# A change to a kernel

A Trainium2 kernel in raw Bass. Each change is traced through the code before it is run; then its result is given, and at the end why.

## The inputs

From the reference program:

~~~python
kernel_name = 'mk_gnn_resnorm_d1_gnn_r64_60270e'
_drawn_inputs = setup_inputs
def setup_inputs(seed: int=0):
    np.random.seed(seed)
    _w = jnp.asarray
    def _rec_inputs():
        import jax
        import jax.numpy as jnp
        _gk = jax.random.key(seed)
        x = -0.000202 + 1 * jax.random.normal(jax.random.fold_in(_gk, 1), (50000, 128), jnp.float32)
        src = jax.random.randint(jax.random.fold_in(_gk, 2), (12500,), 0, 50000, jnp.int32)
        dst = jnp.minimum((50000 * jax.random.uniform(jax.random.fold_in(_gk, 3), (12500,)) ** 2.0).astype(jnp.int32), 49999)
        _o = jnp.argsort(dst, stable=True)
        src = src[_o]
        dst = dst[_o]
        edge_attr_128 = -5.16925e-05 + 1.00005 * jax.random.normal(jax.random.fold_in(_gk, 11), (12500, 128), jnp.float32)
        return (x, src, dst, edge_attr_128)
    x, src, dst, edge_attr_128 = _rec_inputs()
    def _L0_gnn_setup():
        import jax, jax.numpy as jnp
        import numpy as np
        N_NODES = 50000
        N_EDGES = 12500
        X_DIM = 128
        HID = 128
        IN_CH = X_DIM + HID
        OUT_CH = 128
        key = jax.random.key(seed)
        ks = jax.random.split(key, 10)
        x = jax.random.normal(ks[0], (N_NODES, X_DIM), dtype=jnp.float32)
        edge_index = jax.random.randint(ks[1], (2, N_EDGES), 0, N_NODES, dtype=jnp.int64)
        edge_attr = jax.random.normal(ks[2], (N_EDGES, HID), dtype=jnp.float32)
        def lin(k, fan_in, fan_out):
            k1, k2 = jax.random.split(k)
            bound = 1.0 / np.sqrt(fan_in)
            W = jax.random.uniform(k1, (fan_in, fan_out), minval=-bound, maxval=bound, dtype=jnp.float32)
            b = jax.random.uniform(k2, (fan_out,), minval=-bound, maxval=bound, dtype=jnp.float32)
            return (W, b)
        W0, b0 = lin(ks[3], IN_CH, HID)
        W2, b2 = lin(ks[4], HID, HID)
        W3, b3 = lin(ks[5], HID, OUT_CH)
        return {'x': x, 'edge_index': edge_index, 'edge_attr': edge_attr, 'W0': W0, 'b0': b0, 'W2': W2, 'b2': b2, 'W3': W3, 'b3': b3}
    _L0_gnn_all = _L0_gnn_setup()
    _L0_gnn_in = {k: v for k, v in _L0_gnn_all.items() if k in ('W0', 'b0', 'W2', 'b2', 'W3', 'b3')}
    del _L0_gnn_all
    return {'x': x, 'src': src, 'dst': dst, 'edge_attr_128': edge_attr_128, 'L0_gnn_W0': _L0_gnn_in['W0'], 'L0_gnn_b0': _L0_gnn_in['b0'], 'L0_gnn_W2': _L0_gnn_in['W2'], 'L0_gnn_b2': _L0_gnn_in['b2'], 'L0_gnn_W3': _L0_gnn_in['W3'], 'L0_gnn_b3': _L0_gnn_in['b3']}
def setup_inputs(seed=0):
    import zlib
    import numpy as np
    out = dict(_drawn_inputs(seed))
    spreads = {}
    factors = {'L0_gnn_b0': 5.114}
    for name, (base, spread) in spreads.items():
        noise = np.random.default_rng([zlib.crc32(name.encode()), seed]).standard_normal(out[name].shape)
        drawn = base * np.exp(spread * noise) if base else spread * noise
        out[name] = jnp.asarray(drawn.astype(out[name].dtype))
    for name, factor in factors.items():
        out[name] = (out[name] * factor).astype(out[name].dtype)
    return out
~~~

## The kernel

This version passes the check below. Parts that the changes do not touch are left out, as marked.

~~~python
from contextlib import ExitStack
import concourse.bass as bass
from concourse import mybir
ALU = mybir.AluOpType
ACT = mybir.ActivationFunctionType
AX_X = mybir.AxisListType.X
F32 = mybir.dt.float32
BF16 = mybir.dt.bfloat16
I32 = mybir.dt.int32
P = 128
J = 4
EP = 125
DIG = 256
UNIT = 5
NPAY = 4
EPS = 1e-5
ROUND = 12582912.0
SKIP = 65536.0
def gnn_resnorm(nc, x, src, attr, W0, b0, W2, b2, W3, b3, key_rows, x_rows, out):
    N, F = x.shape
    E = src.shape[0]
    assert F == P and E % (EP * J) == 0 and N < DIG * DIG and N < SKIP
    EC = E // EP
    ROWS = J * P
    COLS = J * EP
    ND = -(-N // ROWS)
    NE = EC // J
    NI = ND + NE
    SLOTS = 4
    PASS = EC // UNIT
    LAG = 4
    STEPS = PASS + LAG
    HEAD = 4
    AT_PASS = (HEAD, HEAD + STEPS)
    AT_KEYS = HEAD + 2 * STEPS
    AT_SUMS = AT_KEYS + 4
    AT_GATHER = AT_SUMS + NE - 1
    KEY_PARTS = 5
    AHEAD = 2
    LOOP_GATHER = (ND - 1 - AHEAD - AT_GATHER) // 4
    MID = AT_GATHER + 4 * LOOP_GATHER
    GATHER_END = AT_GATHER + NE - 1
    AT_EDGES = -(-(ND + 5) // 4) * 4
    LOOP_EDGES = (NI - AHEAD - AT_EDGES) // 4
    STEPS_END = NI + 5
    HALF = 16
    BLOCK = P // HALF
    BLOCKS = -(-EC // BLOCK)
    assert PASS % 4 == 0 and LAG == 4 and (NE - 1) % 4 == 0 and EC % UNIT == 0 and HALF * HALF == DIG
    assert MID <= GATHER_END <= AT_EDGES and GATHER_END - NE + 1 + AHEAD < ND
    with ExitStack() as ctx:
        def sb(name, shape, dt=F32):
            return ctx.enter_context(nc.sbuf_tensor(name, shape, dt))
        def psum(name):
            return ctx.enter_context(nc.psum_tensor(name, [P, J * P], F32))
        def sem(name):
            return ctx.enter_context(nc.semaphore(name))
# ... lines 58 to 91 left out
        before = sb("before", [P, P], BF16)
# ... lines 93 to 98 left out
        with ExitStack() as sorting:
            def sb_sort(name, shape, dt=F32):
                return sorting.enter_context(nc.sbuf_tensor(name, shape, dt))
# ... lines 102 to 121 left out
        half_sum = sb("half_sum", [P, HALF])
        digit_sum = sb("digit_sum", [P, DIG])
        totals = sb("totals", [P, DIG])
        start = sb("start", [P, DIG])
        start_i = sb("start_i", [P, 3, DIG], I32)
        start_b = sb("start_b", [P, 2, 2, DIG], BF16)
        picked = sb("picked", [P, 2, DIG])
        pos = sb("pos", [P, EC])
        quot = sb("quot", [P, EC])
        pos_col = sb("pos_col", [P, EC])
        pos_row = sb("pos_row", [P, EC])
        key = sb("key", [P, EC + 1])
        key_i = sb("key_i", [P, EC], I32)
        edge_f = sb("edge_f", [P, EC])
        edge_i = sb("edge_i", [P, EC], I32)
        dup = sb("dup", [P, EC])
        target = sb("target", [P, EC])
        target_i = sb("target_i", [P, EC], I32)
        keyT = sb("keyT", [P, EP])
        keyB = sb("keyB", [P, E])
        attr_sb = sb("attr_sb", [P, SLOTS, J, P])
        same = sb("same", [P, 2 * J, EP])
        lastT = sb("lastT", [P, EC])
        last_w = sb("last_w", [P, P])
        carry = sb("carry", [P, 2, COLS])
        attr_idx = sb("attr_idx", [P, SLOTS, J], I32)
        x_idx = sb("x_idx", [P, SLOTS, J], I32)
        out_idx = sb("out_idx", [P, SLOTS, J], I32)
        xg_sb = sb("xg_sb", [P, 2, J * P])
        x_sb = sb("x_sb", [P, SLOTS, J * P])
        xT = sb("xT", [P, SLOTS, J * P])
        e1 = sb("e1", [P, 2, J * P])
        e2 = sb("e2", [P, 2, J * P])
        m1 = sb("m1", [P, 2, J * P])
        m2 = sb("m2", [P, 2, J * P])
        h1 = sb("h1", [P, 2, J * P])
        h2 = sb("h2", [P, 2, J * P])
        sq = sb("sq", [P, J, P])
        ssq = sb("ssq", [P, 2, J])
        var_eps = sb("var_eps", [P, 2, J])
        rstd = sb("rstd", [P, 2, J])
        o_sb = sb("o_sb", [P, SLOTS, J * P])
        weights_loaded = sem("weights_loaded")
        src_loaded = sem("src_loaded")
        consts_made = sem("consts_made")
        dve_chain = sem("dve_chain")
        pool_waits = sem("pool_waits")
        sp_waits = sem("sp_waits")
        setup_mm = sem("setup_mm")
        b3_ready = sem("b3_ready")
        biases_ready = sem("biases_ready")
        onehot_ready = sem("onehot_ready")
        tables_cleared = sem("tables_cleared")
        nibbles_ready = sem("nibbles_ready")
        blocks_counted = sem("blocks_counted")
        digits_folded = sem("digits_folded")
        hist_done = sem("hist_done")
        start_ready = sem("start_ready")
        rank_ready = sem("rank_ready")
        rank_free = sem("rank_free")
        place_known = sem("place_known")
        col_ready = sem("col_ready")
        pay_act = sem("pay_act")
        pay_pool = sem("pay_pool")
        pay_last_ready = sem("pay_last_ready")
        place_free = sem("place_free")
        permuted = sem("permuted")
        pay_ready = sem("pay_ready")
        key_ready = sem("key_ready")
        key_mm = sem("key_mm")
        keyT_ready = sem("keyT_ready")
        keys_stored = sem("keys_stored")
        keyB_loaded = sem("keyB_loaded")
        index_ready = sem("index_ready")
        attr_idx_ready = sem("attr_idx_ready")
        attr_loaded = [sem(f"attr_loaded{k}") for k in range(SLOTS)]
        same_ready = sem("same_ready")
        same_free = sem("same_free")
        sum_ready = sem("sum_ready")
        last_ready = sem("last_ready")
        last_mm = sem("last_mm")
        last_w_ready = sem("last_w_ready")
        carry_ready = sem("carry_ready")
        x_loaded = [sem(f"x_loaded{k}") for k in range(SLOTS)]
        x_gathered = [sem(f"x_gathered{k}") for k in range(2)]
        x_stashed = [sem(f"x_stashed{k}") for k in range(2)]
        x_idx_ready = sem("x_idx_ready")
        xT_ps_ready = sem("xT_ps_ready")
        xT_ready = sem("xT_ready")
        l1_ready = sem("l1_ready")
        exp1_ready = sem("exp1_ready")
        min1_ready = sem("min1_ready")
        h1_ready = sem("h1_ready")
        l2_ready = sem("l2_ready")
        exp2_ready = sem("exp2_ready")
        min2_ready = sem("min2_ready")
        h2_ready = sem("h2_ready")
        z_ready = sem("z_ready")
        ssq_ready = sem("ssq_ready")
        var_ready = sem("var_ready")
        var_by_pool = sem("var_by_pool")
        rstd_ready = sem("rstd_ready")
        o_ready = sem("o_ready")
        stored = [sem(f"stored{k}") for k in range(SLOTS)]
        scattered = [sem(f"scattered{k}") for k in range(SLOTS)]
        DENSE_ON = [len(range(k, ND, SLOTS)) for k in range(SLOTS)]
        def at_least(eng, semaphore, const, reg=0):
            if isinstance(reg, int):
                if const + reg > 0:
                    eng.wait_ge(semaphore, const + reg)
            else:
                assert const >= 0, const
                eng.wait_ge(semaphore, reg + const)
        def carried_at_least(eng, carrier, semaphore, const, reg=0):
            at_least(eng, semaphore, const, reg)
            if not isinstance(reg, int):
                eng.sem_inc(carrier, 1)
        def cut(ap, const, reg, size):
            if isinstance(reg, int):
                return ap[:, const + reg:const + reg + size]
            return ap[:, bass.ds(reg + const, size)]
        def times(reg, k):
            return reg * k
        def in_pass(batch):
            return 0 <= batch < PASS
        def in_sort(s):
            return AT_PASS[0] <= s < AT_KEYS
        def is_edge(c):
            return c >= ND
        def item_in(c):
            return 0 <= c < NI
        def cols(c):
            return COLS if is_edge(c) else ROWS
        def rows(c):
            return slice(0, EP if is_edge(c) else P)
        def none(*_):
            return []
        def walk(eng, step, hist=none, sort_batch=none, finish=none, first=none, keys=none, before_sums=none, sums=none, middle=none,
                 gather=none, after_gather=none, last=none):
            for c in range(HEAD):
                step(c, 0, 0, hist(c))
            for n in range(2):
                finish(n)
                for t in range(LAG):
                    step(AT_PASS[n] + t, 0, 0, sort_batch(n, t, 0))
                with eng.Fori(0, (PASS - LAG) // 4) as m:
                    for u in range(4):
                        t = LAG + u
                        step(AT_PASS[n] + t, m * 4, m, sort_batch(n, t, m * 4))
                for t in range(PASS, STEPS):
                    step(AT_PASS[n] + t, 0, 0, sort_batch(n, t, 0))
            finish(2)
            first()
            for c in range(AT_KEYS, AT_SUMS):
                step(c, 0, 0, keys(c - AT_KEYS))
            before_sums()
            with eng.Fori(0, (NE - 1) // 4 - 1) as m:
                for u in range(4):
                    step(AT_SUMS + u, m * 4, m, sums(u, m * 4))
            for g in range(NE - 5, NE - 1):
                step(AT_SUMS + g, 0, 0, sums(g, 0))
            middle()
            with eng.Fori(0, LOOP_GATHER) as m:
                for u in range(4):
                    step(AT_GATHER + u, m * 4, m, gather(u, m * 4))
            for c in range(MID, AT_EDGES):
                if c == GATHER_END:
                    after_gather()
                if c == ND + 5:
                    last()
                step(c, 0, 0, gather(c - AT_GATHER, 0) if c < GATHER_END else [])
            if GATHER_END == AT_EDGES:
                after_gather()
            if AT_EDGES == ND + 5:
                last()
            with eng.Fori(0, LOOP_EDGES) as m:
                for u in range(4):
                    step(AT_EDGES + u, m * 4, m, [])
            for c in range(AT_EDGES + 4 * LOOP_EDGES, STEPS_END):
                step(c, 0, 0, [])
        def run(parts, beside):
            beside = list(beside)
            for part in parts:
                part()
                if beside:
                    beside.pop(0)()
            for part in beside:
                part()
        block = ctx.enter_context(nc.Block())
        @block.sync
        def _(sp):
            sp.dma_start(src_i[0:EP, :], src.rearrange("(p c) -> p c", p=EP)).then_inc(src_loaded, 16)
            sp.dma_start(w0x[:], W0[0:P, :]).then_inc(weights_loaded, 16)
            sp.dma_start(w0e[:], W0[P:2 * P, :]).then_inc(weights_loaded, 16)
            sp.dma_start(w2[:], W2[:, :]).then_inc(weights_loaded, 16)
            sp.dma_start(w3[:], W3[:, :]).then_inc(weights_loaded, 16)
            for k, b in enumerate((b0, b2, b3)):
                sp.dma_start(b_in[:, k:k + 1], b.rearrange("(p a) -> p a", a=1)).then_inc(weights_loaded, 16)
            def rows_of(ap, c, m):
                if c == ND - 1:
                    part = ap[N - ROWS:N, :]
                elif isinstance(m, int):
                    part = ap[c * ROWS:(c + 1) * ROWS, :]
                else:
                    part = ap[bass.ds(m * (4 * ROWS) + c * ROWS, ROWS), :]
                return part.rearrange("(p j) f -> p (j f)", p=P)
            def x_rows_of(e, r):
                part = x_rows[bass.ds(r * EP + e * EP, EP), :] if not isinstance(r, int) else x_rows[e * EP:(e + 1) * EP, :]
                return part
            def stash(e, r):
                carried_at_least(sp, sp_waits, x_gathered[e % 2], 64 * (e // 2 + 1), times(r, 32))
                sp.dma_start(x_rows_of(e, r), xg_sb[0:EP, e % 2, :]).then_inc(x_stashed[e % 2], 16)
            def load(c, m4, m):
                k = c % SLOTS
                if not item_in(c):
                    return
                carried_at_least(sp, sp_waits, xT_ps_ready, c - SLOTS + 1, m4)
                if not is_edge(c):
                    sp.dma_start(x_sb[:, k, :], rows_of(x, c, m)).then_inc(x_loaded[k], 16)
                else:
                    e = c - ND
                    carried_at_least(sp, sp_waits, x_stashed[e % 2], 16 * (e // 2 + 1), times(m, 32))
                    sp.dma_start(x_sb[0:EP, k, :], x_rows_of(e, m4)).then_inc(x_loaded[k], 16)
            def step(c, m4, m, beside):
                load(c + AHEAD, m4, m)
                i = c - 4
                if 0 <= i < ND:
                    carried_at_least(sp, sp_waits, o_ready, i + 1, m4)
                    if i == ND - 1:
                        sp.wait_ge(stored[(i - 1) % SLOTS], 16 * DENSE_ON[(i - 1) % SLOTS])
                    sp.dma_start(rows_of(out, i, m), o_sb[:, i % SLOTS, :]).then_inc(stored[i % SLOTS], 16)
                for part in beside:
                    part()
            for c in range(AHEAD):
                load(c, 0, 0)
            def first():
                sp.wait_ge(keyT_ready, 1)
                sp.dma_start(key_rows.rearrange("(c e) -> c e", e=EP), keyT[0:EC, :]).then_inc(keys_stored, 16)
                sp.wait_ge(keys_stored, 16)
                load_keys(0)
            def load_keys(part):
                size = E // KEY_PARTS
                sp.dma_start(keyB[:, part * size:(part + 1) * size],
                             key_rows[part * size:(part + 1) * size].rearrange("(a e) -> a e", a=1).to_broadcast([P, size]))\
                    .then_inc(keyB_loaded, 16)
            def keys(c):
                return [lambda part=part: load_keys(part) for part in (2 * c + 1, 2 * c + 2) if part < KEY_PARTS]
            walk(sp, step, first=first, keys=keys, gather=lambda e, r: [lambda: stash(e, r)], after_gather=lambda: stash(NE - 1, 0))
            for k in range(SLOTS):
                sp.wait_ge(stored[k], 16 * DENSE_ON[k])
        @block.gpsimd
        def _(pool):
# ... lines 374 to 376 left out
            nc.gpsimd.memset(nibble_hot[:], 0.0).then_inc(tables_cleared, 1)
            pool.wait_ge(biases_ready, 1)
            def sort_batch(n, t, r):
                b = t - 3
                if not in_pass(b):
                    return []
                def one(u):
                    def do():
                        c = UNIT * b + u
                        done = n * EC + c
                        if u == 0:
                            carried_at_least(pool, pool_waits, pay_pool, done, times(r, UNIT))
                            nc.gpsimd.tensor_copy(pay_last[0:EP, :], cut(pay[0:EP, NPAY - 1, :], c, times(r, UNIT), UNIT))\
                                .then_inc(pay_last_ready, 1)
                            carried_at_least(pool, pool_waits, pay_last_ready, n * PASS + b + 1, r)
                        carried_at_least(pool, pool_waits, col_ready, done + 1, times(r, UNIT))
                        carried_at_least(pool, pool_waits, place_free, done + 1, times(r, UNIT))
                        nc.gpsimd.tensor_scalar(col_pay[0:EP, UNIT * (b % 2) + u, NPAY - 1, :],
                                                col_hot[0:EP, UNIT * (b % 4) + u, :],
                                                pay_last[0:EP, u:u + 1], None, ALU.mult).then_inc(pay_pool, 1)
                    return do
                return [one(u) for u in range(UNIT)]
            def gather_attr(g, r):
                gp = g % SLOTS
                carried_at_least(pool, pool_waits, same_free, 2 * J + J * (g - SLOTS + 1), times(r, J))
                carried_at_least(pool, pool_waits, attr_idx_ready, g + 1, r)
                for j in range(J):
                    nc.gpsimd.indirect_dma_start(
                        out=attr_sb[0:EP, gp, j, :], out_offset=None, in_=attr[:, :],
                        in_offset=bass.IndirectOffsetOnAxis(ap=attr_idx[0:EP, gp, j:j + 1], axis=0),
                    ).then_inc(attr_loaded[gp], 16)
            def gather_x(e, r):
                gp = e % 2
                carried_at_least(pool, pool_waits, x_stashed[gp], 16 * (e // 2), times(r, 8))
                carried_at_least(pool, pool_waits, x_idx_ready, e + 1, r)
                for j in range(J):
                    nc.gpsimd.indirect_dma_start(
                        out=xg_sb[0:EP, gp, j * P:(j + 1) * P], out_offset=None, in_=x[:, :],
                        in_offset=bass.IndirectOffsetOnAxis(ap=x_idx[0:EP, e % SLOTS, j:j + 1], axis=0),
                    ).then_inc(x_gathered[gp], 16)
            def scatter_out(c, m4, m):
                k = c % SLOTS
                e = c - ND
                carried_at_least(pool, pool_waits, o_ready, c + 1, m4)
                for j in range(J):
                    nc.gpsimd.indirect_dma_start(
                        out=out[:, :], out_offset=bass.IndirectOffsetOnAxis(ap=out_idx[0:EP, k, j:j + 1], axis=0),
                        in_=o_sb[0:EP, k, j * P:(j + 1) * P], in_offset=None,
                        bounds_check=N - 1, oob_is_err=False,
                    ).then_inc(scattered[k], 16)
            def step(c, m4, m, beside):
                for part in beside:
                    part()
                if item_in(c - 5) and is_edge(c - 5):
                    scatter_out(c - 5, m4, m)
                if item_in(c - 3):
                    i = c - 3
                    q = rows(i)
                    if in_sort(c):
                        carried_at_least(pool, pool_waits, ssq_ready, i + 1, m4)
                        nc.gpsimd.tensor_scalar(var_eps[q, i % 2, :], ssq[q, i % 2, :], EPS, None, ALU.add).then_inc(var_by_pool, 1)
                        at_least(pool, var_by_pool, i + 1 - (HEAD - 3), m4)
                    else:
                        at_least(pool, var_ready, i + 1 - (2 * STEPS if c >= AT_KEYS else 0), m4)
                    carried_at_least(pool, pool_waits, o_ready, i - 1, m4)
                    nc.gpsimd.tensor_tensor(rstd[q, i % 2, :], var_eps[q, i % 2, :], neg_half[q, :], ALU.pow)\
                        .then_inc(rstd_ready, 1)
            def finish(n):
                if n < 2:
                    pool.wait_ge(pay_ready, n + 1)
            def first():
                gather_attr(0, 0)
                gather_attr(1, 0)
            def last():
                for k in range(SLOTS):
                    pool.wait_ge(stored[k], 16 * DENSE_ON[k])
            walk(pool, step, finish=finish, first=first, last=last,
                 sort_batch=sort_batch,
                 sums=lambda g, r: [lambda: gather_attr(g + 2, r)] if g + 2 < NE else [],
                 middle=lambda: gather_x(0, 0),
                 gather=lambda e, r: [lambda: gather_x(e + 1, r)])
            for k in range(SLOTS):
                pool.wait_ge(scattered[k], 64 * len([i for i in range(ND, NI) if i % SLOTS == k]))
        @block.tensor
        def _(pe):
            T = nc.tensor
            def small_products():
                pe.sem_inc(place_free, 2 * UNIT)
                pe.sem_inc(same_free, 2 * J)
                pe.sem_inc(sum_ready, 2)
                pe.wait_ge(weights_loaded, 16 * 7)
                pe.wait_ge(b3_ready, 1)
                T.matmul(l1_ps[:, 0:1], w2[:], minus_one[:], start=True, stop=True)
                T.matmul(l2_ps[:, 0:1], center[:], b_in[:, 2:3], start=True, stop=False)
                T.matmul(l2_ps[:, 0:1], w3c[:], minus_one[:], start=False, stop=True).then_inc(setup_mm, 1)
                pe.wait_ge(b3_ready, 2)
                T.matmul(z_ps[0][:, 0:1], w0x[:], bias_x[:], start=True, stop=True).then_inc(setup_mm, 1)
                pe.wait_ge(biases_ready, 1)
                for k in range(2):
                    mm = T.transpose(z_ps[k][0:3, 0:P], bias_parts[:, k, :], ident[:])
                mm.then_inc(setup_mm, 1)
                pe.wait_ge(biases_ready, 2)
            def clear(bank, first):
                return T.matmul(bank[0:EP, :], ones[0:EP, 0:EP], zeros_b[0:EP, :], start=first, stop=not first,
                                skip_group_check=True)
            def hist(c):
                n = c // 2
                bank = rank_ps[n]
                def count_blocks():
                    pe.wait_ge(nibbles_ready, n + 1)
                    for g in range(BLOCKS):
                        mm = T.matmul(bank[:, 0:P], nibble_hot[0:EP, 0, g * P:(g + 1) * P], nibble_hot[0:EP, 1, g * P:(g + 1) * P],
                                      start=(g == 0), stop=(g == BLOCKS - 1))
                    mm.then_inc(blocks_counted, 1)
                def total():
                    pe.wait_ge(digits_folded, n + 1)
                    T.matmul(bank[0:EP, 0:DIG], ones_f[:, 0:EP], digit_sum[:], start=True, stop=True).then_inc(hist_done, 1)
                return [count_blocks if c % 2 == 0 else total]
            def sort_batch(n, t, r):
                reg = times(r, UNIT)
# ... lines 497 to 506 left out
                def place(u):
                    b = t - 4
                    done = n * EC + UNIT * b + u
                    at_least(pe, pay_act, done + 1, reg)
                    at_least(pe, pay_pool, done + 1, reg)
                    T.matmul(perm_ps[0:EP, 0:NPAY * EC], row_hot[0:EP, UNIT * (b % 4) + u, :],
                             col_pay[0:EP, UNIT * (b % 2) + u, :, :].rearrange("p k c -> p (k c)"),
                             start=False, stop=False, skip_group_check=True).then_inc(place_free, 1)
                def piece(u):
                    if in_pass(t - 1):
                        rank(u)
                    if in_pass(t - 4):
                        place(u)
                return [lambda u=u: piece(u) for u in range(UNIT)]
            def finish(n):
                if n > 0:
# ... lines 523 to 533 left out
            def first():
                pe.wait_ge(key_ready, 1)
                T.matmul(rank_ps[0][0:EP, 0:EC], next_row[0:EP, 0:EP], key[0:EP, 0:EC], start=True, stop=False)
                T.matmul(rank_ps[0][0:EP, 0:EC], next_col[0:EP, 0:EP], key[0:EP, 1:EC + 1],
                         start=False, stop=True).then_inc(key_mm, 1)
                T.transpose(perm_ps[0:EC, 0:EP], key[0:EP, 0:EC], ident[0:EP, 0:EP]).then_inc(key_mm, 1)
                pe.wait_ge(index_ready, 1)
            def sums(g, r):
                def one(j):
                    def do():
                        if j == 0:
                            at_least(pe, attr_loaded[g % SLOTS], 64 * (g // SLOTS + 1), times(r, 64 // SLOTS))
                            at_least(pe, sum_ready, g + 1, r)
                        at_least(pe, same_ready, J * g + j + 1, times(r, J))
                        T.matmul(rank_ps[g % 2][:, j * EP:(j + 1) * EP], attr_sb[0:EP, g % SLOTS, j, :],
                                 same[0:EP, J * (g % 2) + j, :],
                                 start=(j == 0), stop=(j == J - 1), skip_group_check=True).then_inc(same_free, 1)
                    return do
                return [one(j) for j in range(J)]
            def middle():
                for part in sums(NE - 1, 0):
                    part()
                pe.wait_ge(last_ready, 1)
                T.matmul(perm_ps[0:EC, 0:P], lastT[:], w0e[:], start=True, stop=True).then_inc(last_mm, 1)
            def add_bias(ps, k, n, done):
                T.matmul(ps, bias_rows[0:3, k, :], ones_row[0:3, 0:n], start=False, stop=True).then_inc(done, 1)
# ... lines 560 to 576 left out
            def turn(c, m4, m):
                q = EP if is_edge(c) else P
                at_least(pe, x_loaded[c % SLOTS], 16 * (c // SLOTS + 1), times(m, 16))
                at_least(pe, xT_ready, c, m4)
                for j in range(J):
                    mm = T.transpose(xT_ps[:, j * q:(j + 1) * q], x_sb[0:q, c % SLOTS, j * P:(j + 1) * P],
                                     ident[0:q, 0:q])
                mm.then_inc(xT_ps_ready, 1)
            def layer2(c, m4):
                n = cols(c)
                at_least(pe, h1_ready, c + 1, m4)
                at_least(pe, h2_ready, c, m4)
                if in_sort(c + 2):
                    T.matmul(l2_ps[:, 0:n], w2[:], h1[:, c % 2, 0:n], start=True, stop=False)
                    add_bias(l2_ps[:, 0:n], 1, n, l2_ready)
                else:
                    T.matmul(l2_ps[:, 0:n], w2[:], h1[:, c % 2, 0:n], start=True, stop=True).then_inc(l2_ready, 1)
            def layer3(c, m4):
                q = EP if is_edge(c) else P
                at_least(pe, h2_ready, c + 1, m4)
                at_least(pe, o_ready, c - 1, m4)
                for j in range(J):
                    z = z_ps[c % 2][0:q, j * P:(j + 1) * P]
                    T.matmul(z, xT[:, c % SLOTS, j * q:(j + 1) * q], center[:], start=True, stop=False)
                    mm = T.matmul(z, h2[:, c % 2, j * q:(j + 1) * q], w3c[:], start=False, stop=True)
                mm.then_inc(z_ready, 1)
            def step(c, m4, m, beside):
                parts = []
                if item_in(c - 1):
                    parts.append(lambda: layer1(c - 1, m4, m))
                if item_in(c):
                    parts.append(lambda: turn(c, m4, m))
                if item_in(c - 2):
                    parts.append(lambda: layer2(c - 2, m4))
                if item_in(c - 3):
                    parts.append(lambda: layer3(c - 3, m4))
                run(parts, beside)
            small_products()
            walk(pe, step, hist=hist, sort_batch=sort_batch, finish=finish, first=first, sums=sums, middle=middle)
        @block.scalar
        def _(act):
            A = nc.scalar
            def sort_batch(n, t, r):
                b = t - 3
                if not in_pass(b):
                    return []
                def one(u):
                    def do():
                        c = UNIT * b + u
                        at_least(act, col_ready, n * EC + c + 1, times(r, UNIT))
                        at_least(act, place_free, n * EC + c + 1, times(r, UNIT))
                        for k in range(NPAY - 1):
                            paid = A.activation(col_pay[0:EP, UNIT * (b % 2) + u, k, :],
                                                col_hot[0:EP, UNIT * (b % 4) + u, :], ACT.Copy,
                                                scale=cut(pay[0:EP, k, :], c, times(r, UNIT), 1))
                        paid.then_inc(pay_act, 1)
                    return do
                return [one(u) for u in range(UNIT)]
            def finish(n):
                if n < 2:
                    act.wait_ge(pay_ready, n + 1)
            def copy_sums(g, r):
                def do():
                    at_least(act, same_free, 2 * J + J * (g + 1), times(r, J))
                    A.copy(cut(sumT[:, :], COLS * g, times(r, COLS), COLS), rank_ps[g % 2][:, 0:COLS]).then_inc(sum_ready, 1)
                return [list] * (J + 1) + [do]
            def turned(c, m4):
                n = cols(c)
                at_least(act, xT_ps_ready, c + 1, m4)
                at_least(act, z_ready, c - SLOTS + 1, m4)
                A.activation(xT[:, c % SLOTS, 0:n], xT_ps[:, 0:n], ACT.Identity, bias=bias_x[:, 0:1]).then_inc(xT_ready, 1)
            def exp(c, m4, ps, ready, bias, e, free, done):
                n = cols(c)
                at_least(act, ready, c + 1, m4)
                at_least(act, free, c - 1, m4)
                A.activation(e[:, c % 2, 0:n], ps[:, 0:n], ACT.Exp, bias=bias[:, 0:1]).then_inc(done, 1)
            def squares(c, m4):
                q = rows(c)
                at_least(act, z_ready, c + 1, m4)
                at_least(act, rstd_ready, c - 1, m4)
                at_least(act, ssq_ready, c, m4)
                for j in range(J):
                    t = A.activation(sq[q, j, :], z_ps[c % 2][q, j * P:(j + 1) * P], ACT.Square,
                                     scale=float(P) ** -0.5, accum_out=ssq[q, c % 2, j:j + 1])
                t.then_inc(ssq_ready, 1)
            def variance(c, m4):
                q = rows(c)
                at_least(act, ssq_ready, c + 1, m4)
                A.activation(var_eps[q, c % 2, :], ssq[q, c % 2, :], ACT.Identity, bias=eps[q, 0:1]).then_inc(var_ready, 1)
            def step(c, m4, m, beside):
                parts = []
                if item_in(c - 1):
                    parts.append(lambda: exp(c - 1, m4, l1_ps, l1_ready, minus_one if in_sort(c) else bias1, e1,
                                             h1_ready, exp1_ready))
                if item_in(c):
                    parts.append(lambda: turned(c, m4))
                if item_in(c - 2):
                    parts.append(lambda: exp(c - 2, m4, l2_ps, l2_ready, minus_one if in_sort(c) else bias2, e2,
                                             h2_ready, exp2_ready))
                if item_in(c - 3):
                    parts.append(lambda: squares(c - 3, m4))
                    if not in_sort(c):
                        parts.append(lambda: variance(c - 3, m4))
                run(parts, beside)
            act.wait_ge(biases_ready, 1)
            walk(act, step, finish=finish, sort_batch=sort_batch, sums=copy_sums,
                 middle=lambda: copy_sums(NE - 1, 0)[-1]())
        @block.vector
        def _(dve):
            chain = [0]
            def link(ins):
                chain[0] += 1
                ins.then_inc(dve_chain, 1)
                dve.wait_ge(dve_chain, chain[0])
            V = nc.vector
# ... lines 692 to 744 left out
            def digits():
                dve.wait_ge(src_loaded, 16)
                V.tensor_scalar(digit_i[0:EP, 0, :], src_i[0:EP, :], 8, None, ALU.logical_shift_right)
                link(V.tensor_scalar(digit_i[0:EP, 1, :], src_i[0:EP, :], DIG - 1, None, ALU.bitwise_and))
                link(V.tensor_copy(pay[0:EP, 0:2, 0:EC], digit_i[0:EP, :, :]))
            def make_onehot(d, const, reg, slot):
                V.tensor_scalar(onehot[0:EP, slot, :], count[0:EP, :], cut(pay[0:EP, d, :], const, reg, 1), None,
                                ALU.is_equal).then_inc(onehot_ready, 1)
            def hist(c):
# ... lines 754 to 766 left out
                def fold():
                    dve.wait_ge(blocks_counted, n + 1)
                    link(V.tensor_tensor(block_sum[:], rank_ps[n][:, 0:P], same_block[:], ALU.mult))
                    link(V.reduce_sum(half_sum[:], block_sum[:].rearrange("p (k v) -> p v k", v=HALF), AX_X))
                    V.tensor_tensor(digit_sum[:].rearrange("p (a v) -> p a v", v=HALF),
                                    half_sum[:].rearrange("p (a v) -> p a v", a=1).to_broadcast([P, HALF, HALF]),
                                    same_half[:].rearrange("p (a v) -> p a v", v=HALF), ALU.mult).then_inc(digits_folded, 1)
                return [nibbles if c % 2 == 0 else fold]
            def starts():
                for n in range(2):
# ... lines 777 to 786 left out
            def sort_batch(n, t, r):
# ... lines 788 to 791 left out
                def digit(u):
                    if not in_pass(t):
                        return
                    c = UNIT * t + u
                    at_least(dve, rank_ready, ranked + c - 6, reg)
                    make_onehot(1 - n, c, reg, c % (2 * UNIT))
                def extract(u):
                    if not in_pass(t - 1 if u >= 0 else t - 2):
                        return
                    c = UNIT * (t - 1) + u
                    at_least(dve, rank_ready, ranked + c + 2, reg)
                    V.scalar_tensor_tensor(out=picked[0:EP, c % 2, :], in0=rank_ps[c % 2][0:EP, 0:DIG], scalar=0.0,
                                           in1=onehot[0:EP, c % (2 * UNIT), :], op0=ALU.add, op1=ALU.mult,
                                           accum_out=cut(pos[0:EP, :], c, reg, 1)).then_inc(rank_free, 1)
                def quotient():
                    if not in_pass(t - 2):
                        return
                    at_least(dve, rank_free, n * EC + old + UNIT + 1, reg)
                    V.tensor_scalar(cut(quot[0:EP, :], old, reg, UNIT), cut(pos[0:EP, :], old, reg, UNIT),
                                    1.0 / EP, -(EP // 2) / EP, ALU.mult, ALU.add).then_inc(place_known, 1)
                def column():
                    if not in_pass(t - 2):
                        return
                    at_least(dve, place_known, known + 1, r3)
                    V.tensor_scalar(cut(pos_col[0:EP, :], old, reg, UNIT), cut(quot[0:EP, :], old, reg, UNIT),
                                    ROUND, ROUND, ALU.add, ALU.subtract).then_inc(place_known, 1)
                def row():
                    if not in_pass(t - 2):
                        return
                    at_least(dve, place_known, known + 2, r3)
                    V.scalar_tensor_tensor(out=cut(pos_row[0:EP, :], old, reg, UNIT), in0=cut(pos_col[0:EP, :], old, reg, UNIT),
                                           scalar=-float(EP), in1=cut(pos[0:EP, :], old, reg, UNIT),
                                           op0=ALU.mult, op1=ALU.add).then_inc(place_known, 1)
                def hots(u):
                    if not in_pass(t - 2):
                        return
                    if u == 0:
                        at_least(dve, place_known, known + 3, r3)
                    at_least(dve, place_free, n * EC + old + u - 2 * UNIT + 1, reg)
                    slot = UNIT * ((t - 2) % 4) + u
                    V.tensor_scalar(row_hot[0:EP, slot, :], count[0:EP, 0:EP], cut(pos_row[0:EP, :], old + u, reg, 1), None,
                                    ALU.is_equal)
                    V.tensor_scalar(col_hot[0:EP, slot, :], count[0:EP, 0:EC], cut(pos_col[0:EP, :], old + u, reg, 1), None,
                                    ALU.is_equal).then_inc(col_ready, 1)
                return [lambda: (extract(-1), digit(0), quotient(), digit(1), column()),
                        lambda: (extract(0), row(), digit(2), hots(0)),
                        lambda: (extract(1), hots(1)),
                        lambda: (extract(2), digit(3), hots(2)),
                        lambda: (extract(3), digit(4), hots(3), hots(4))]
            def finish(n):
                if n == 0:
                    starts()
                    dve.sem_inc(pay_ready, 1)
                else:
                    dve.wait_ge(permuted, n)
                    V.tensor_copy(pay[0:EP, :, 0:EC], perm_ps[0:EP, 0:NPAY * EC].rearrange("p (k c) -> p k c", k=NPAY))\
                        .then_inc(pay_ready, 1)
                dve.wait_ge(pay_ready, n + 1)
            def attr_indices(g, r):
                gp = g % SLOTS
                at_least(dve, attr_loaded[gp], 64 * (g // SLOTS), times(r, 64 // SLOTS))
                V.tensor_copy(attr_idx[0:EP, gp, :], cut(edge_i[0:EP, :], J * g, times(r, J), J)).then_inc(attr_idx_ready, 1)
            def x_indices(e, r):
                at_least(dve, x_gathered[e % 2], 64 * (e // 2 - 1), times(r, 32))
                V.tensor_copy(x_idx[0:EP, e % SLOTS, :], cut(key_i[0:EP, :], J * e, times(r, J), J)).then_inc(x_idx_ready, 1)
            def gather(e, r):
                return [list] * 3 + [lambda: x_indices(e + 2, r)] if e + 2 < NE else []
            def first():
                V.scalar_tensor_tensor(out=edge_f[0:EP, :], in0=pay[0:EP, 2, 0:EC], scalar=float(EC),
                                       in1=pay[0:EP, 3, 0:EC], op0=ALU.mult, op1=ALU.add)
                V.scalar_tensor_tensor(out=key[0:EP, 0:EC], in0=pay[0:EP, 0, 0:EC], scalar=float(DIG),
                                       in1=pay[0:EP, 1, 0:EC], op0=ALU.mult, op1=ALU.add).then_inc(key_ready, 1)
                dve.wait_ge(key_ready, 1)
                V.tensor_copy(key_i[0:EP, :], key[0:EP, 0:EC])
                V.tensor_copy(edge_i[0:EP, :], edge_f[0:EP, :])
                dve.wait_ge(key_mm, 2)
                V.tensor_copy(keyT[0:EC, :], perm_ps[0:EC, 0:EP]).then_inc(keyT_ready, 1)
                link(V.tensor_tensor(dup[0:EP, :], key[0:EP, 0:EC], rank_ps[0][0:EP, 0:EC], ALU.is_equal))
                link(V.scalar_tensor_tensor(out=target[0:EP, :], in0=dup[0:EP, :], scalar=SKIP, in1=key[0:EP, 0:EC],
                                            op0=ALU.mult, op1=ALU.add))
                V.tensor_copy(target_i[0:EP, :], target[0:EP, :]).then_inc(index_ready, 1)
                dve.wait_ge(index_ready, 1)
                for g in range(3):
                    attr_indices(g, 0)
            def before_sums():
                dve.wait_ge(keyB_loaded, 16 * KEY_PARTS)
                for part in sums(-1, 0):
                    part()
            def sums(g, r):
                def one(j):
                    def do():
                        c = J * (g + 1) + j
                        at_least(dve, same_free, c + 1, times(r, J))
                        V.tensor_scalar(same[0:EP, c % (2 * J), :], cut(keyB[0:EP, :], EP * c, times(r, J * EP), EP),
                                        cut(key[0:EP, :], c, times(r, J), 1), None, ALU.is_equal).then_inc(same_ready, 1)
                    return do
                return [one(j) for j in range(J)] + ([lambda: attr_indices(g + 3, r)] if 0 <= g < NE - 3 else [])
            def middle():
                x_indices(0, 0)
                x_indices(1, 0)
                dve.wait_ge(sum_ready, NE + 2)
                last = sumT[:, :].rearrange("p (c e) -> p c e", e=EP)[:, :, EP - 1]
                V.tensor_copy(lastT[:], last).then_inc(last_ready, 1)
                dve.wait_ge(last_ready, 1)
                V.memset(last, 0.0)
                dve.wait_ge(last_mm, 1)
                V.tensor_copy(last_w[0:EC, :], perm_ps[0:EC, 0:P]).then_inc(last_w_ready, 1)
            def elu(s, c, m4, ps, bias, neg_bias, e, exp_ready, mn, min_ready, h, used, done):
                n = cols(c)
                at_least(dve, exp_ready, c + 1, m4)
                if in_sort(s):
                    at_least(dve, used, c - 1, m4)
                    V.scalar_tensor_tensor(out=h[:, c % 2, 0:n], in0=e[:, c % 2, 0:n], scalar=1.0, in1=ps[:, 0:n],
                                           op0=ALU.min, op1=ALU.max).then_inc(done, 1)
                    return
                at_least(dve, done, c - 1, m4)
                V.tensor_scalar(mn[:, c % 2, 0:n], e[:, c % 2, 0:n], 1.0, bias[:, 0:1], ALU.min, ALU.add).then_inc(min_ready, 1)
                at_least(dve, min_ready, c + 1 - (2 * STEPS if s >= AT_KEYS else 0), m4)
                at_least(dve, used, c - 1, m4)
                V.scalar_tensor_tensor(out=h[:, c % 2, 0:n], in0=ps[:, 0:n], scalar=neg_bias[:, 0:1],
                                       in1=mn[:, c % 2, 0:n], op0=ALU.max, op1=ALU.add).then_inc(done, 1)
            def carries(c, m4, m):
                e = c - ND
                at_least(dve, l1_ready, c - 1, m4)
                if c == ND:
                    dve.wait_ge(last_w_ready, 1)
                V.tensor_scalar(carry[0:EC, c % 2, :], cut(keyB[0:EC, :], e * COLS, times(m, 4 * COLS), COLS),
                                keyT[0:EC, EP - 1:EP], None, ALU.is_equal).then_inc(carry_ready, 1)
            def normalise(c, m4, m):
# ... lines 921 to 923 left out
                if is_edge(c):
# ... lines 925 to 927 left out
                    V.tensor_copy(out_idx[0:EP, k, :], cut(target_i[0:EP, :], (c - ND) * J, times(m, 4 * J), J))
                else:
                    at_least(dve, stored[k], 16 * (c // SLOTS), times(m, 16))
                V.tensor_tensor(o_sb[q, k, :].rearrange("p (j f) -> p j f", j=J),
# ... lines 932 to 934 left out
            def step(c, m4, m, beside):
                def first_layer():
                    if item_in(c) and is_edge(c):
                        carries(c, m4, m)
                    if item_in(c - 1):
                        elu(c, c - 1, m4, l1_ps, bias1, neg_bias1, e1, exp1_ready, m1, min1_ready, h1, l2_ready, h1_ready)
                def second_layer():
                    if item_in(c - 4):
                        normalise(c - 4, m4, m)
                    if item_in(c - 2):
                        elu(c, c - 2, m4, l2_ps, bias2, neg_bias2, e2, exp2_ready, m2, min2_ready, h2, z_ready, h2_ready)
                run([list, first_layer, second_layer], beside)
            constants()
            biases()
            digits()
            walk(dve, step, hist=hist, sort_batch=sort_batch, finish=finish, first=first, before_sums=before_sums,
                 sums=sums, middle=middle, gather=gather)
_INS = ['x', 'src', 'edge_attr_128', 'L0_gnn_W0', 'L0_gnn_b0', 'L0_gnn_W2', 'L0_gnn_b2', 'L0_gnn_W3', 'L0_gnn_b3']
def kernel(**inputs):
# ... lines 954 to 959 left out
    for name in _INS:
        a = _np.ascontiguousarray(inputs[name])
        arrays[f"in_{name}_dram"] = a
        args.append(nc.dram_tensor(f"in_{name}_dram", a.shape, _mybir.dt.from_np(a.dtype), kind="ExternalInput").ap())
    key_rows = nc.dram_tensor("key_rows_dram", inputs['src'].shape, _mybir.dt.float32, kind="Internal").ap()
    out = nc.dram_tensor("out_0_dram", inputs['x'].shape, _mybir.dt.float32, kind="ExternalOutput").ap()
    x_rows = nc.dram_tensor('x_rows_dram', (inputs['src'].shape[0] // J, J * inputs['x'].shape[1]), _mybir.dt.float32, kind='Internal').ap()
# ... lines 967 to 970 left out
~~~

## The check

Each version is built for the chip and then run in the instruction-level simulator with its race detector on. The run must end, and the outputs must be finite and agree with the reference within bounds. A version can fail by a data race, a semaphore race, a deadlock, NaN or inf, wrong values, a read of memory that it has not written, or a refusal by the build. The simulator fills memory that was never written with NaN and refuses most reads of bytes that still belong to an earlier tile. The race detector takes semaphore waits and drains, with what follows from them, as order. Queue order serves between TensorE's matmuls and transposes, except in the row-tile case below; on another engine it does not order a compute instruction's write after an earlier compute instruction's read, whatever the distance. It also counts as data races, when nothing orders them, two engines on one PSUM bank and 32-partition quadrant, reads included; two matmuls from different row tiles of one tiling mode into one bank and quadrant; and two Pool instructions in which different Q7 cores both read or both write the same 16 partitions, the cores being counted from each operand's start partition. A wait on an engine's compute instruction covers its earlier compute instructions. Most reads of SBUF or PSUM bytes last written under another tensor's name are refused, padding included.

## Change 1, to the kernel above

~~~diff
--- before.py
+++ after.py
@@ -147,7 +147,7 @@
         attr_idx = sb("attr_idx", [P, SLOTS, J], I32)
         x_idx = sb("x_idx", [P, SLOTS, J], I32)
         out_idx = sb("out_idx", [P, SLOTS, J], I32)
-        xg_sb = sb("xg_sb", [P, 2, J * P])
+        xg_sb = sb("xg_sb", [P, SLOTS, J * P])
         x_sb = sb("x_sb", [P, SLOTS, J * P])
         xT = sb("xT", [P, SLOTS, J * P])
         e1 = sb("e1", [P, 2, J * P])
@@ -330,7 +330,7 @@
                 return part
             def stash(e, r):
                 carried_at_least(sp, sp_waits, x_gathered[e % 2], 64 * (e // 2 + 1), times(r, 32))
-                sp.dma_start(x_rows_of(e, r), xg_sb[0:EP, e % 2, :]).then_inc(x_stashed[e % 2], 16)
+                sp.dma_start(x_rows_of(e, r), xg_sb[0:EP, e % SLOTS, :]).then_inc(x_stashed[e % 2], 16)
             def load(c, m4, m):
                 k = c % SLOTS
                 if not item_in(c):
@@ -407,11 +407,11 @@
                     ).then_inc(attr_loaded[gp], 16)
             def gather_x(e, r):
                 gp = e % 2
-                carried_at_least(pool, pool_waits, x_stashed[gp], 16 * (e // 2), times(r, 8))
+                carried_at_least(pool, pool_waits, x_stashed[gp], 16 * (e // 2 - 1), times(r, 8))
                 carried_at_least(pool, pool_waits, x_idx_ready, e + 1, r)
                 for j in range(J):
                     nc.gpsimd.indirect_dma_start(
-                        out=xg_sb[0:EP, gp, j * P:(j + 1) * P], out_offset=None, in_=x[:, :],
+                        out=xg_sb[0:EP, e % SLOTS, j * P:(j + 1) * P], out_offset=None, in_=x[:, :],
                         in_offset=bass.IndirectOffsetOnAxis(ap=x_idx[0:EP, e % SLOTS, j:j + 1], axis=0),
                     ).then_inc(x_gathered[gp], 16)
             def scatter_out(c, m4, m):
@@ -445,16 +445,15 @@
                 if n < 2:
                     pool.wait_ge(pay_ready, n + 1)
             def first():
-                gather_attr(0, 0)
-                gather_attr(1, 0)
+                for g in range(3):
+                    gather_attr(g, 0)
             def last():
                 for k in range(SLOTS):
                     pool.wait_ge(stored[k], 16 * DENSE_ON[k])
             walk(pool, step, finish=finish, first=first, last=last,
                  sort_batch=sort_batch,
-                 sums=lambda g, r: [lambda: gather_attr(g + 2, r)] if g + 2 < NE else [],
-                 middle=lambda: gather_x(0, 0),
-                 gather=lambda e, r: [lambda: gather_x(e + 1, r)])
+                 sums=lambda g, r: [lambda: gather_attr(g + 3, r) if g + 3 < NE else gather_x(g + 3 - NE, 0)],
+                 gather=lambda e, r: [lambda: gather_x(e + 2, r)] if e + 2 < NE else [])
             for k in range(SLOTS):
                 pool.wait_ge(scattered[k], 64 * len([i for i in range(ND, NI) if i % SLOTS == k]))
         @block.tensor
@@ -854,8 +853,14 @@
             def x_indices(e, r):
                 at_least(dve, x_gathered[e % 2], 64 * (e // 2 - 1), times(r, 32))
                 V.tensor_copy(x_idx[0:EP, e % SLOTS, :], cut(key_i[0:EP, :], J * e, times(r, J), J)).then_inc(x_idx_ready, 1)
+            def next_indices(g, r):
+                if 0 <= g < NE - SLOTS:
+                    attr_indices(g + SLOTS, r)
+                elif g == NE - SLOTS:
+                    for e in range(3):
+                        x_indices(e, 0)
             def gather(e, r):
-                return [list] * 3 + [lambda: x_indices(e + 2, r)] if e + 2 < NE else []
+                return [list] * 3 + [lambda: x_indices(e + 3, r)] if e + 3 < NE else []
             def first():
                 V.scalar_tensor_tensor(out=edge_f[0:EP, :], in0=pay[0:EP, 2, 0:EC], scalar=float(EC),
                                        in1=pay[0:EP, 3, 0:EC], op0=ALU.mult, op1=ALU.add)
@@ -871,24 +876,24 @@
                                             op0=ALU.mult, op1=ALU.add))
                 V.tensor_copy(target_i[0:EP, :], target[0:EP, :]).then_inc(index_ready, 1)
                 dve.wait_ge(index_ready, 1)
-                for g in range(3):
+                for g in range(SLOTS):
                     attr_indices(g, 0)
             def before_sums():
-                dve.wait_ge(keyB_loaded, 16 * KEY_PARTS)
+                dve.wait_ge(keyB_loaded, 16)
                 for part in sums(-1, 0):
                     part()
             def sums(g, r):
                 def one(j):
                     def do():
                         c = J * (g + 1) + j
+                        if c == J * 2:
+                            dve.wait_ge(keyB_loaded, 16 * KEY_PARTS)
                         at_least(dve, same_free, c + 1, times(r, J))
                         V.tensor_scalar(same[0:EP, c % (2 * J), :], cut(keyB[0:EP, :], EP * c, times(r, J * EP), EP),
                                         cut(key[0:EP, :], c, times(r, J), 1), None, ALU.is_equal).then_inc(same_ready, 1)
                     return do
-                return [one(j) for j in range(J)] + ([lambda: attr_indices(g + 3, r)] if 0 <= g < NE - 3 else [])
+                return [one(j) for j in range(J)] + [lambda: next_indices(g, r)]
             def middle():
-                x_indices(0, 0)
-                x_indices(1, 0)
                 dve.wait_ge(sum_ready, NE + 2)
                 last = sumT[:, :].rearrange("p (c e) -> p c e", e=EP)[:, :, EP - 1]
                 V.tensor_copy(lastT[:], last).then_inc(last_ready, 1)
~~~

### Trace

**1. The diff, hunk by hunk.**
- `xg_sb`: shape `[P, 2, J*P]` becomes `[P, SLOTS, J*P]`, 4 KiB more per partition.
- `stash`: reads slot `e % SLOTS`; semaphores stay `x_gathered[e % 2]` and `x_stashed[e % 2]`.
- `gather_x`: writes slot `e % SLOTS`; its wait on `x_stashed[gp]` drops by 16.
- Pool `first` and `walk`: three attribute gathers up front, `gather_attr(g + 3)` in `sums`, x gathers 0 and 1 at the end of `sums`, then `gather_x(e + 2)`.
- DVE `next_indices` and `gather`: attribute indices four ahead, x indices three ahead.
- DVE `first`: four `attr_indices`.
- `before_sums`: the `keyB_loaded` wait drops from 80 to 16; the wait for 80 moves to `c == J * 2`.
- `middle`: its two `x_indices` calls leave.

**2. Constants.** N = 50000 and E = 12500 give EC = 100, ND = 98, NE = 25, NI = 123, STEPS = 24, AT_KEYS = 52, AT_SUMS = 56, AT_GATHER = 80, LOOP_GATHER = 3, MID = 92, GATHER_END = AT_EDGES = 104.

**3. Size of `xg_sb`.** The row grows from 4096 to 8192 bytes. Many allocations are in left-out lines, so the SBUF total cannot be formed. Nothing printed shows an overflow.

**4. Attribute gathers: slots and counts.** Does the earlier issue overwrite a slot in use? `gather_attr(3)` waits `same_free` ≥ 8 + 4*(3-4+1) = 8, the initial credit; its slot 3 is fresh. `gather_attr(4)`, issued in sums 1, waits 8 + 4 = 12, so sums 0 has read slot 0. In the loop (5 trips, g = 0..19) gathers 3..22 are issued; static g = 20, 21 issue 23 and 24; g = 22, 23 issue `gather_x(0)` and `gather_x(1)`. All 25 are issued once. Two gathers on one `attr_loaded[gp]` are separated by the PE's wait for the first, carried through `same_free`. This closes.

**5. Attribute indices.** DVE `first` fills slots 0..3. `attr_indices(4)` in sums 0 waits `attr_loaded[0]` ≥ 64, which is gather 0 complete, and gather 0 is its only possible contributor because gather 4 needs `attr_idx_ready` ≥ 5. Static g = 20 makes index 24; g = 21 makes x indices 0, 1, 2, each with a wait of at most 0. No cycle: `gather_x(0)` needs `x_idx_ready` ≥ 1, which DVE gives at g = 21.

**6. The new early read of `keyB`: columns.** `sums(-1, 0)` and `sums(0, r)` use c = 0..7, columns 0..999. Part 0 covers columns 0..2499. At g = 1, j = 0, c = 8, the wait for 80 comes before any further column. Inside the loop the constant test puts that wait in the u = 1 body of every trip, harmless after the first. The columns are right if a count of 16 means that part 0 has landed.

**7. Does 16 mean part 0?** The five loads all end `.then_inc(keyB_loaded, 16)`. `load_keys(0)` goes out in SP `first()`; the `keys` lists issue parts 1 and 2 at step 52, and 3 and 4 at step 53. What SP waits for between part 0 and part 1 is in `step(52)`: `load(54)` waits `xT_ps_ready` ≥ 51, then `o_ready` ≥ 49. Neither follows from a completion of part 0, for no printed engine waits on `keyB_loaded` before DVE's `before_sums`, which comes after DVE's steps 52..55. The next SP steps wait on the same two kinds of semaphore.

So up to five loads may be in flight on one semaphore when DVE executes `dve.wait_ge(keyB_loaded, 16)`. The Trainium skill's DMA page says a DMA's increment of 16 is made of separate +1 writes by engines that finish independently, that completion is not FIFO per issuing engine, and that two DMAs in flight on one semaphore can let a wait pass before the earlier has landed. Ten increments of part 0 with six of part 1 satisfy 16. The same SP queue does not order the increments of part 0 and part 1.

**8. What follows from it.** The wait can be met by different increments: that is a semaphore race. It also leaves the `tensor_scalar` read of `keyB[0:EP, 0:125]` unordered against part 0's write. The old wait was for 80, the total of all five, which no mixture can meet early.

**9. x gathers: slot reuse.** `gather_x(e)` now waits `x_stashed[gp]` ≥ 16*(e//2 - 1). For e = 4: 16, intended as stash 0 complete, which frees slot 0. For e = 2: 0, fresh slot 2. In the register loop the constant for e + 2 = 2..5 is 0 or 16, so the non-negative assertion holds; `times(r, 8)` adds 32 per trip of four, matching two stashes per parity. The intended arithmetic is right.

**10. x gathers: who can meet the waits?** `gather_x(0)` and `gather_x(2)` both increment `x_gathered[0]`, 64 each. `gather_x(2)` waits `x_stashed[0]` ≥ 0, and `x_idx_ready` ≥ 3, whose third increment comes from `x_indices(2, 0)` with no wait on a gather. So both can be in flight when SP's `stash(0)` waits `x_gathered[0]` ≥ 64. Eight DMAs then feed one count of 64, and the stash may read slot 0 before gather 0 has landed. Formerly `gather_x(2)` waited for stash 0, which itself had waited for gather 0, so only one was outstanding.

The same holds on `x_stashed[0]`: stash 0 and stash 2 may both be in flight when `gather_x(4)` waits for 16, because stash 2 waits only for gathers. It also touches `x_indices(4)`, which waits `x_gathered[0]` ≥ 64 before overwriting index slot 0. Four data slots were kept on two semaphores.

**11. Remaining counts.** `gather` on Pool issues 2..13 in the loop and 14..24 statically; `x_indices(e + 3)` makes 3..24. `stash(24)` in `after_gather` has its gather. No deadlock appears. Left-out `normalise` and `finish` lines are untouched by the diff.

**12. Weighing.** Two places wait for less than the total of the DMAs that may be in flight on the semaphore. The `keyB_loaded` wait for 16 is reached first, just before the sums, with parts 1 to 4 unordered behind part 0; the `x_gathered` and `x_stashed` waits follow later. Each has an associated possible data race, but the root and likeliest first report is the wait that increments of several DMAs can meet. Wrong values would need an unlucky timing, while the ambiguity stands on every schedule. The forecast is a semaphore race, with a data race on `keyB` as the alternative label.

Verdict before the run: it fails with a semaphore race (chance of passing: 6 in 100).

### Result

The version failed with a semaphore race.

~~~text
SemaphoreRace: SP (I-493) waits for semaphore $148 x_gathered0 >= 64, which can be met by Pool (I-1676) (incremented it to 16), Pool (I-1679) (incremented it to 32), Pool (I-1682) (incremented it to 48), Pool (I-1685) (incremented it to 64) and also by Pool (I-1722) (incremented it to 80), Pool (I-1725) (incremented it to 96), Pool (I-1728) (incremented it to 112), Pool (I-1731) (incremented it to 128): on hardware the wait may pass after either.
~~~

## Trying a fix

Step 10 found this: Pool's I-1676 to I-1685 (16 to 64) are likely gather 0, I-1722 to I-1731 (80 to 128) gather 2, and SP's I-493 stash 0's wait on x_gathered0. Each slot needs its own semaphores; step 7's `keyB_loaded` slip is mended too.

~~~diff
--- before.py
+++ after.py
@@ -192,4 +192,5 @@
         keyT_ready = sem("keyT_ready")
         keys_stored = sem("keys_stored")
+        keyB_first = sem("keyB_first")
         keyB_loaded = sem("keyB_loaded")
         index_ready = sem("index_ready")
@@ -204,6 +205,6 @@
         carry_ready = sem("carry_ready")
         x_loaded = [sem(f"x_loaded{k}") for k in range(SLOTS)]
-        x_gathered = [sem(f"x_gathered{k}") for k in range(2)]
-        x_stashed = [sem(f"x_stashed{k}") for k in range(2)]
+        x_gathered = [sem(f"x_gathered{k}") for k in range(SLOTS)]
+        x_stashed = [sem(f"x_stashed{k}") for k in range(SLOTS)]
         x_idx_ready = sem("x_idx_ready")
         xT_ps_ready = sem("xT_ps_ready")
@@ -330,6 +331,6 @@
                 return part
             def stash(e, r):
-                carried_at_least(sp, sp_waits, x_gathered[e % 2], 64 * (e // 2 + 1), times(r, 32))
-                sp.dma_start(x_rows_of(e, r), xg_sb[0:EP, e % SLOTS, :]).then_inc(x_stashed[e % 2], 16)
+                carried_at_least(sp, sp_waits, x_gathered[e % SLOTS], 64 * (e // SLOTS + 1), times(r, 64 // SLOTS))
+                sp.dma_start(x_rows_of(e, r), xg_sb[0:EP, e % SLOTS, :]).then_inc(x_stashed[e % SLOTS], 16)
             def load(c, m4, m):
                 k = c % SLOTS
@@ -341,5 +342,5 @@
                 else:
                     e = c - ND
-                    carried_at_least(sp, sp_waits, x_stashed[e % 2], 16 * (e // 2 + 1), times(m, 32))
+                    carried_at_least(sp, sp_waits, x_stashed[e % SLOTS], 16 * (e // SLOTS + 1), times(m, 16))
                     sp.dma_start(x_sb[0:EP, k, :], x_rows_of(e, m4)).then_inc(x_loaded[k], 16)
             def step(c, m4, m, beside):
@@ -364,5 +365,5 @@
                 sp.dma_start(keyB[:, part * size:(part + 1) * size],
                              key_rows[part * size:(part + 1) * size].rearrange("(a e) -> a e", a=1).to_broadcast([P, size]))\
-                    .then_inc(keyB_loaded, 16)
+                    .then_inc(keyB_loaded if part else keyB_first, 16)
             def keys(c):
                 return [lambda part=part: load_keys(part) for part in (2 * c + 1, 2 * c + 2) if part < KEY_PARTS]
@@ -407,6 +408,6 @@
                     ).then_inc(attr_loaded[gp], 16)
             def gather_x(e, r):
-                gp = e % 2
-                carried_at_least(pool, pool_waits, x_stashed[gp], 16 * (e // 2 - 1), times(r, 8))
+                gp = e % SLOTS
+                carried_at_least(pool, pool_waits, x_stashed[gp], 16 * (e // SLOTS), times(r, 16 // SLOTS))
                 carried_at_least(pool, pool_waits, x_idx_ready, e + 1, r)
                 for j in range(J):
@@ -852,5 +853,5 @@
                 V.tensor_copy(attr_idx[0:EP, gp, :], cut(edge_i[0:EP, :], J * g, times(r, J), J)).then_inc(attr_idx_ready, 1)
             def x_indices(e, r):
-                at_least(dve, x_gathered[e % 2], 64 * (e // 2 - 1), times(r, 32))
+                at_least(dve, x_gathered[e % SLOTS], 64 * (e // SLOTS), times(r, 64 // SLOTS))
                 V.tensor_copy(x_idx[0:EP, e % SLOTS, :], cut(key_i[0:EP, :], J * e, times(r, J), J)).then_inc(x_idx_ready, 1)
             def next_indices(g, r):
@@ -880,5 +881,5 @@
                     attr_indices(g, 0)
             def before_sums():
-                dve.wait_ge(keyB_loaded, 16)
+                dve.wait_ge(keyB_first, 16)
                 for part in sums(-1, 0):
                     part()
@@ -888,5 +889,5 @@
                         c = J * (g + 1) + j
                         if c == J * 2:
-                            dve.wait_ge(keyB_loaded, 16 * KEY_PARTS)
+                            dve.wait_ge(keyB_loaded, 16 * (KEY_PARTS - 1))
                         at_least(dve, same_free, c + 1, times(r, J))
                         V.tensor_scalar(same[0:EP, c % (2 * J), :], cut(keyB[0:EP, :], EP * c, times(r, J * EP), EP),
~~~

With a semaphore per slot, gather e + 4 waits for stash e, which waited for gather e, so no count of 64 or 16 can be met by another gather or stash. Each trip of four adds 64 and 16 per slot, as the register terms say. `keyB_first` counts part 0 alone; the other four parts total 64. Five more semaphores and an unseen fault in the earlier index writes are the remaining risks, judged small. Chance of passing: 88 in 100.

The patched version passed the check.

The pass confirms that the patched version clears the reported race; it was not run on a chip. The patch cures the fault and keeps the four slots and earlier gathers. The `keyB_first` hunk, untested alone, mends no fault: "step 7's `keyB_loaded` slip" is false, because the order of DVE's step 55 already covered part 0. That hunk gives up no overlap, and the printed code shows no further place to mend.

## Why change 1 failed

The Trainium skill's DMA page gives the rule: one semaphore per in-flight slot, not one per stream, since the completions of two DMAs in flight can fill a count early. Before the change, `16 * (e // 2)` made each gather wait for the stash two gathers back, which had waited for its own gather, so each semaphore had one gather outstanding. A chip could stash rows that have not landed (not run).

The trace in hindsight. Step 10 decided it: "Eight DMAs then feed one count of 64" is the message. Step 12 ranked it second, and its "likeliest first report" on `keyB_loaded` is false: the report is `x_gathered0`.

Steps 7 and 8 missed an order. DVE's step 55, before `before_sums`, waits `exp1_ready` ≥ 55. ACT reaches that `exp` after `turned(54)`, which waits for the PE's `turn(54)`, and that waits for the completion of `load(54)`, which SP issued after part 0. Both transfers span 128 partitions, which by the Trainium skill's DMA page means all 16 DMA engines, and an engine's increment lands only after every earlier write of that engine. Part 0 has therefore landed when DVE reaches its wait for 16.

So step 7's "up to five loads may be in flight" and step 8's "that is a semaphore race" and "unordered against part 0's write" are false, and step 7's mixture of ten and six increments cannot be all that the wait finds. Step 12 counts a fault too many: its "Each has an associated possible data race" does not hold for `keyB`. The patched version moved part 0 to `keyB_first`, so its pass alone does not show this; the code does.

The `x_stashed` and `x_indices` doubts of step 10 are removed by the repair.

To carry over. When a ring of DMA buffers gets more slots and its reuse wait is relaxed, check for each wait on its semaphores that every increment which the wait does not count is ordered after the wait or after the increments that it counts. Here four slots shared two semaphores, and gather 2's increments were ordered after neither.
